# A change to a kernel

A Trainium2 kernel in Tile for eight cores. Each change is traced through the code before it is run; then its result is given, and at the end why.

## The inputs

From the reference program:

~~~python
kernel_name = 'mk_decoder_preln_d1_seqx_r2_efd7c8'
~~~

The reference program's inputs, by name, type and shape, before any split over the cores:

~~~text
x: bfloat16 [4, 1024, 512]
ctx_1024: bfloat16 [4, 1024, 512]
L0_attn_Wq: bfloat16 [512, 512]
L0_attn_bq: bfloat16 [512]
L0_attn_Wk: bfloat16 [512, 512]
L0_attn_bk: bfloat16 [512]
L0_attn_Wv: bfloat16 [512, 512]
L0_attn_bv: bfloat16 [512]
L0_attn_Wf: bfloat16 [512, 512]
L0_attn_bf: bfloat16 [512]
L0_xattn_Wq_w: bfloat16 [512, 512]
L0_xattn_Wq_b: bfloat16 [512]
L0_xattn_Wk_w: bfloat16 [512, 512]
L0_xattn_Wk_b: bfloat16 [512]
L0_xattn_Wv_w: bfloat16 [512, 512]
L0_xattn_Wv_b: bfloat16 [512]
L0_xattn_Wo_w: bfloat16 [512, 512]
L0_xattn_Wo_b: bfloat16 [512]
L0_xattn_pos_emb: bfloat16 [32, 64]
L0_ffn_ln_g: bfloat16 [512]
L0_ffn_ln_b: bfloat16 [512]
L0_ffn_bn_g: bfloat16 [512]
L0_ffn_bn_b: bfloat16 [512]
L0_ffn_bn_mean: bfloat16 [512]
L0_ffn_bn_var: bfloat16 [512]
L0_ffn_Wr: bfloat16 [512, 8]
L0_ffn_br: bfloat16 [8]
L0_ffn_W_down: bfloat16 [8, 512, 64]
L0_ffn_b_down: bfloat16 [8, 64]
L0_ffn_W_up: bfloat16 [8, 64, 512]
L0_ffn_b_up: bfloat16 [8, 512]
~~~

## The kernel

This version passes the check below.

~~~python
import numpy as np
from concourse import bass, mybir
dt = mybir.dt
OP = mybir.AluOpType
AF = mybir.ActivationFunctionType
F32, F16, BF16 = dt.float32, dt.float16, dt.bfloat16
AX = mybir.AxisListType.X
EPS = 1e-5
R32 = float(np.sqrt(32.0))
def input_shard_spec():
    return {
        "x": (("core_a", "core_b"), "hbm", None),
        "ctx_1024": (("core_a", "core_b"), None, None),
    }
def _consts():
    p = np.arange(128)
    k = np.arange(128)
    c = {}
    c["ident"] = np.eye(128)
    c["negI"] = -np.eye(128)
    col = (4 * np.arange(32)[None, :] + np.arange(4)[:, None]).reshape(128)
    c["tri"] = 0.125 * (k[:, None] >= col[None, :])
    ind = np.zeros((128, 8, 32))
    for ch in range(8):
        ind[:, ch, 0:ch] = 0.125
    c["ind"] = ind.reshape(128, 256)
    key = (512 * np.arange(2)[:, None, None] + 4 * np.arange(128)[None, None, :] + np.arange(4)[None, :, None]).reshape(1024)
    st = np.zeros((128, 1024))
    for ch in range(8):
        st[ch] = st[32 + ch] = (key // 128 == ch)
    st[64] = (1024 - key) / 8.0
    st[65] = 1536.0
    c["step"] = st
    m = np.zeros((128, 16, 8))
    m[p, (p // 4) % 16, :] = 1
    c["maskq"] = m.reshape(128, 128)
    s = np.zeros((128, 2, 32))
    s[p, 0, p // 8] = 1
    s[p, 1, 16 + p // 8] = 1
    c["sel"] = s.reshape(128, 64)
    r = np.zeros((128, 4, 128))
    r[p, p // 32, :] = (k[None, :] % 32 == p[:, None] % 32)
    c["rep"] = r.reshape(128, 512)
    f = {}
    f["thr"] = 1536.0 + 4 * np.arange(4)[None, :] + (p % 4)[:, None]
    j = p % 8
    t = (j - 2) / 4.0
    f["e2"] = np.stack([np.where(j < 7, t, 1.0), np.where(j < 7, t + 0.25, 1.0)], 1)
    f["ident8"] = np.tile(np.eye(8), (16, 1))
    f["ridx"] = np.tile(8.0 - np.arange(8), (128, 1))
    return c, f
def kernel(tc, ins, outs):
    nc = tc.nc
    V, A, G, PE, SP = nc.vector, nc.scalar, nc.gpsimd, nc.tensor, nc.sync
    out = outs[0]
    MM = PE.matmul
    from contextlib import ExitStack
    es = ExitStack()
    with es:
        cp = es.enter_context(tc.sbuf_pool(name="const", bufs=1))
        b1 = es.enter_context(tc.psum_pool(name="b1", bufs=2))
        b2 = es.enter_context(tc.psum_pool(name="b2", bufs=3))
        dram = es.enter_context(tc.tile_pool(name="dram", bufs=4, space=bass.MemoryType.DRAM))
        def ps1(dtype=F32):
            return b1.tile([128, 512 if dtype == F32 else 1024], dtype, tag="b1", name="p1")
        def ps2():
            return b2.tile([128, 1024], F32, tag="b2", name="p2")
        ch, cf = _consts()
        C = {}
        t = cp.tile([128, 128], F16, name="k_ident")
        SP.dma_start(out=t[:], in_=nc.inline_tensor(ch["ident"].astype(np.float16), name="c_ident")[:, :])
        C["ident"] = t
        xb = cp.tile([128, 4, 512], BF16, name="xb")
        xv = ins["x"][0].rearrange("(t p) n -> p t n", p=128)
        SP.dma_start(out=xb[:, 0, :], in_=xv[:, 0, :])
        def rest_consts():
            names = ["rep", "negI", "tri", "ind", "step", "maskq", "sel"]
            arr = np.concatenate([ch[n] for n in names], 1).astype(np.float16)
            kt = cp.tile(list(arr.shape), F16, name="k_pack")
            d = nc.inline_tensor(np.ascontiguousarray(arr), name="c_pack")
            A.dma_start(out=kt[:, 0:512], in_=d[:, 0:512])
            o = 0
            for n in names:
                C[n] = kt[:, o:o + ch[n].shape[1]]
                o += ch[n].shape[1]
            fn = ["thr", "e2", "ident8", "ridx"]
            farr = np.concatenate([cf[n] for n in fn], 1).astype(np.float32)
            ft = cp.tile(list(farr.shape), F32, name="k_f32")
            fd = nc.inline_tensor(np.ascontiguousarray(farr), name="c_f32")
            o = 0
            for n in fn:
                C[n] = ft[:, o:o + cf[n].shape[1]]
                o += cf[n].shape[1]
            def later():
                SP.dma_start(out=kt[:, 512:], in_=d[:, 512:])
                SP.dma_start(out=ft[:], in_=fd[:, :])
            return later
        ident = C["ident"]
        mhalf = cp.tile([128, 1], F32, name="mhalf")
        G.memset(mhalf[:], -0.5)
        def wload(name, eng):
            t = cp.tile([128, 4, 512], BF16, name="w_" + name)
            eng.dma_start(out=t[:], in_=ins[name][:, :].rearrange("(g p) n -> p g n", p=128))
            return t
        def bcast(name):
            t = cp.tile([128, 512], BF16, name="bc_" + name)
            SP.dma_start(out=t[:], in_=ins[name][None, :].to_broadcast([128, 512]))
            return t
        bnames = ["L0_attn_bq", "L0_attn_bk", "L0_xattn_Wq_b", "L0_xattn_Wk_b", "L0_ffn_ln_g", "L0_ffn_ln_b",
                  "L0_ffn_bn_g", "L0_ffn_bn_b", "L0_ffn_bn_mean", "L0_ffn_bn_var"]
        brow = cp.tile([36, 128], BF16, name="brow")
        brow0 = cp.tile([8, 128], BF16, name="brow0")
        Wq = wload("L0_attn_Wq", A)
        for i, n in enumerate(bnames[:2]):
            SP.dma_start(out=brow0[4 * i:4 * i + 4, :], in_=ins[n][:].rearrange("(g p) -> g p", p=128))
        later = rest_consts()
        Wk = wload("L0_attn_Wk", SP)
        bvp = cp.tile([128, 8, 32], BF16, name="bvp")
        for par in range(2):
            SP.dma_start(out=bvp[64 * par:64 * par + 64, :, :],
                         in_=ins["L0_attn_bv"][:].rearrange("(o c e d) -> e o c d", o=1, e=2, d=32)[par].to_broadcast([64, 8, 32]))
        for i, n in enumerate(bnames[2:]):
            SP.dma_start(out=brow[4 * i:4 * i + 4, :], in_=ins[n][:].rearrange("(g p) -> g p", p=128))
        SP.dma_start(out=brow[32:36, :], in_=ins["L0_ffn_b_down"][:, :].rearrange("(c e) h -> c e h", e=2))
        Wv = wload("L0_attn_Wv", A)
        SP.dma_start(out=xb[:, 1:4, :], in_=xv[:, 1:4, :])
        cx_nat = ins["ctx_1024"][0].rearrange("(t p) n -> p t n", p=128)
        later()
        bf = bcast("L0_attn_bf")
        xbo = bcast("L0_xattn_Wo_b")
        Wf = wload("L0_attn_Wf", SP)
        identb = cp.tile([128, 128], BF16, name="identb")
        V.tensor_copy(identb[:], ident[:])
        bcol = cp.tile([128, 44], F32, name="bcol")
        cb_ = {n: bcol[:, 4 * i:4 * i + 4] for i, n in enumerate(bnames)}
        bd = bcol[:, 40:44]
        bq8 = cb_["L0_attn_bq"]
        bk = cb_["L0_attn_bk"]
        xbq = cb_["L0_xattn_Wq_b"]
        xbk = cb_["L0_xattn_Wk_b"]
        lng, lnb = cb_["L0_ffn_ln_g"], cb_["L0_ffn_ln_b"]
        bng, bnb = cb_["L0_ffn_bn_g"], cb_["L0_ffn_bn_b"]
        bnm, bnv = cb_["L0_ffn_bn_mean"], cb_["L0_ffn_bn_var"]
        def bias0():
            pt_ = ps1(BF16)
            PE.transpose(pt_[:, 0:8], brow0[:], identb[0:8, 0:8])
            V.tensor_copy(bcol[:, 0:8], pt_[:, 0:8])
            V.tensor_scalar(bq8, bq8, 8.0, None, OP.mult)
        def bias1():
            pt_ = ps1(BF16)
            PE.transpose(pt_[:, 0:36], brow[:], identb[0:36, 0:36])
            V.tensor_copy(bcol[:, 8:44], pt_[:, 0:36])
            V.tensor_scalar(xbq, xbq, 1.0 / R32, None, OP.mult)
        work = es.enter_context(tc.sbuf_pool(name="work", bufs=2))
        small = es.enter_context(tc.sbuf_pool(name="small", bufs=4))
        def stats(x_ap):
            st = small.tile([128, 6], F32, name="st")
            mv = small.tile([128, 2], F32, name="mv")
            V.bn_stats(st[:], x_ap)
            V.bn_aggr(mv[:], st[:])
            return mv
        def rstd_of(mv):
            r = small.tile([128, 1], F32, name="rstd")
            G.tensor_scalar(r[:], mv[:, 1:2], EPS, None, OP.add)
            G.tensor_tensor(r[:], r[:], mhalf[:], OP.pow)
            return r
        def ln(x_ap, out_ap):
            mv = stats(x_ap)
            r = rstd_of(mv)
            V.tensor_scalar(out_ap, x_ap, mv[:, 0:1], r[:], OP.subtract, OP.mult)
        def ln_g(x_ap, out_ap):
            mv = stats(x_ap)
            yield
            r = rstd_of(mv)
            yield
            V.tensor_scalar(out_ap, x_ap, mv[:, 0:1], r[:], OP.subtract, OP.mult)
            yield
        def transp4(src, name):
            pt = ps1(F16)
            for g in range(4):
                PE.transpose(pt[:, 128 * g:128 * g + 128], src[:, 128 * g:128 * g + 128], ident[:])
            dst = work.tile([128, 4, 128], F16, name="zT")
            A.activation(dst[:].rearrange("p g n -> p (g n)"), pt[:, 0:512], AF.Copy)
            return dst
        KT = cp.tile([128, 4, 1024], F16, name="KT")
        Vx = cp.tile([128, 8, 512], F16, name="Vx")
        WqT = cp.tile([128, 4, 512], BF16, name="WqT")
        WoT = cp.tile([128, 4, 512], BF16, name="WoT")
        Eext = cp.tile([128, 4, 8], F16, name="Eext")
        pes = ExitStack()
        pp = pes.enter_context(tc.sbuf_pool(name="prep", bufs=1))
        cx = pp.tile([128, 8, 512], BF16, name="cx")
        A.dma_start(out=cx[:], in_=cx_nat)
        xbv = pp.tile([128, 512], BF16, name="xbv")
        SP.dma_start(out=xbv[:], in_=ins["L0_xattn_Wv_b"][None, :].to_broadcast([128, 512]))
        WkT = pp.tile([128, 4, 512], BF16, name="WkT")
        WvT = pp.tile([128, 4, 512], BF16, name="WvT")
        nats = {}
        for n in ("Wk_w", "Wq_w", "Wv_w", "Wo_w"):
            nats[n] = pp.tile([128, 4, 512], BF16, name="nat_" + n)
            (SP if n in ("Wk_w", "Wv_w") else A).dma_start(
                out=nats[n][:], in_=ins["L0_xattn_" + n][:, :].rearrange("(g p) n -> p g n", p=128))
        Ee = pp.tile([128, 80], F32, name="Ee")
        for r in range(4):
            G.dma_start(out=Ee[32 * r:32 * r + 32, 3:67], in_=ins["L0_xattn_pos_emb"][:, :])
        cxT = pp.tile([128, 4, 1024], BF16, name="cxT")
        def p_w(T, n, g):
            pt = ps1(BF16)
            for o in range(4):
                PE.transpose(pt[:, 128 * o:128 * o + 128], nats[n][:, o, 128 * g:128 * g + 128], identb[:])
            A.activation(T[:, g, :], pt[:, 0:512], AF.Copy)
        def p_cx(g):
            pt = ps1(BF16)
            for t in range(8):
                PE.transpose(pt[:, 128 * t:128 * t + 128], cx[:, t, 128 * g:128 * g + 128], identb[:])
            A.activation(cxT[:, g, :], pt[:], AF.Copy)
        def p_k(hg):
            p2 = ps2()
            for half in range(2):
                for g in range(4):
                    MM(p2[:, 512 * half:512 * half + 512], lhsT=WkT[:, g, 128 * hg:128 * hg + 128],
                       rhs=cxT[:, g, 512 * half:512 * half + 512], start=g == 0, stop=g == 3)
            A.activation(KT[:, hg, :], p2[:], AF.Identity, bias=xbk[:, hg:hg + 1])
        def p_v(c):
            b2_, kk = c // 4, c % 4
            p1 = ps1()
            for g in range(4):
                MM(p1[:], lhsT=cxT[:, g, 512 * b2_:512 * b2_ + 512].rearrange("p (b k) -> p k b", k=4)[:, kk, :],
                   rhs=WvT[:, g, :], start=g == 0, stop=g == 3)
            V.tensor_tensor(Vx[:, c, :], p1[:], xbv[:], OP.add)
        def p_e():
            V.tensor_copy(Ee[:, 0:3], Ee[:, 3:4].to_broadcast([128, 3]))
            V.tensor_copy(Ee[:, 67:80], Ee[:, 66:67].to_broadcast([128, 13]))
            Dd = pp.tile([128, 80], F32, name="Dd")
            V.memset(Dd[:], 0.0)
            V.tensor_tensor(Dd[:, 0:79], Ee[:, 1:80], Ee[:, 0:79], OP.subtract)
            bs = pp.tile([128, 4, 1], F32, name="bs")
            for a4 in range(4):
                sl = slice(32 * a4, 32 * a4 + 32)
                o = 4 * a4 + 1
                def vw(t, off, n):
                    return t[sl, off:off + 64].rearrange("p (a s) -> p a s", s=16)[:, :, 0:n]
                V.tensor_scalar(Eext[sl, :, 0:7], vw(Dd, o, 7), 4 * R32, None, OP.mult)
                V.tensor_scalar(bs[sl], vw(Ee, o, 1), R32, None, OP.mult)
            for j in range(7):
                V.scalar_tensor_tensor(bs[:], Eext[:, :, j:j + 1], -(j - 2) / 4.0, bs[:], OP.mult, OP.add)
            V.tensor_copy(Eext[:, :, 7:8], bs[:])
        from functools import partial as pf
        prep = [bias1] + [pf(p_w, WkT, "Wk_w", g) for g in range(4)] + [pf(p_cx, g) for g in range(4)]
        prep += [p_e] + [pf(p_k, 0)] + [pf(p_w, WqT, "Wq_w", g) for g in range(4)] + [pf(p_k, g) for g in (1, 2, 3)]
        prep += [pf(p_w, WvT, "Wv_w", g) for g in range(4)] + [pf(p_v, c) for c in range(8)]
        prep += [pf(p_w, WoT, "Wo_w", g) for g in range(4)]
        Wd = cp.tile([128, 4, 8, 64], BF16, name="Wd")
        Wu = cp.tile([128, 4, 512], BF16, name="Wu")
        bup = cp.tile([8, 512], BF16, name="bup")
        Wr = cp.tile([128, 4, 8], F32, name="Wr")
        brb = cp.tile([128, 8], F32, name="brb")
        bnr = cp.tile([128, 4], F32, name="bnr")
        def ffn_load():
            for g in range(4):
                A.dma_start(out=Wd[:, g, :, :], in_=ins["L0_ffn_W_down"][:, 128 * g:128 * g + 128, :].rearrange("e p h -> p e h"))
            A.dma_start(out=Wu[:], in_=ins["L0_ffn_W_up"][:, :, :].rearrange("(c e) h n -> (e h) c n", e=2))
            A.dma_start(out=bup[:], in_=ins["L0_ffn_b_up"][:, :])
            G.dma_start(out=Wr[:], in_=ins["L0_ffn_Wr"][:, :].rearrange("(g p) e -> p g e", p=128))
            G.dma_start(out=brb[:], in_=ins["L0_ffn_br"][None, :].to_broadcast([128, 8]))
            G.tensor_scalar(bnr[:], bnv[:], EPS, None, OP.add)
            G.tensor_tensor(bnr[:], bnr[:], mhalf[:].to_broadcast([128, 4]), OP.pow)
            G.tensor_tensor(bng[:], bng[:], bnr[:], OP.mult)
        x2 = cp.tile([128, 4, 512], F32, name="x2")
        hT = cp.tile([128, 4, 4, 128], F16, name="hT")
        zs = cp.tile([128, 4, 4], F32, name="zs")
        tq2 = []
        for i in range(2):
            tq2.append(cp.tile([128, 128], F16, name=f"tq{i}"))
            G.memset(tq2[i][:], 0.0)
            G.memset(tq2[i][64:66, :], 1.0)
        QTm2 = []
        for i in range(2):
            QTm2.append(cp.tile([128, 4, 128, 4], F16, name=f"QTm{i}"))
            G.memset(QTm2[i][:].rearrange("p a b c -> p (a b c)"), 0.0)
        S = {}
        qTm = cp.tile([128, 16, 128], F16, name="qTm")
        G.memset(qTm[:].rearrange("p a b -> p (a b)"), 0.0)
        def self_pre(qt):
            z0 = work.tile([128, 512], F16, name="z0", bufs=1)
            yield from ln_g(xb[:, qt, :], z0[:])
            z0T = transp4(z0, "z0T")
            yield
            if qt == 0:
                bias0()
            p1 = ps1()
            for cg in range(4):
                for g in range(4):
                    MM(p1[:, 128 * cg:128 * cg + 128], lhsT=Wq[:, g, 128 * cg:128 * cg + 128], rhs=z0T[:, g, :],
                       start=g == 0, stop=g == 3)
            qv = qTm[:].rearrange("p (g c) r -> p c g r", c=4)
            for c4 in range(4):
                sl = slice(32 * c4, 32 * c4 + 32)
                V.scalar_tensor_tensor(qv[sl, c4, :, :], p1[sl, :].rearrange("p (g r) -> p g r", g=4), 8.0,
                                       bq8[sl, :, None].to_broadcast([32, 4, 128]), OP.mult, OP.add)
            yield
            p1 = ps1()
            for cg in range(4):
                for g in range(4):
                    MM(p1[:, 128 * cg:128 * cg + 128], lhsT=Wk[:, g, 128 * cg:128 * cg + 128], rhs=z0T[:, g, :],
                       start=g == 0, stop=g == 3)
            kn = work.tile([128, 4, 128], F16, name="kn", bufs=1)
            for cg in range(4):
                A.activation(kn[:, cg, :], p1[:, 128 * cg:128 * cg + 128], AF.Identity, bias=bk[:, cg:cg + 1])
            kT = work.tile([128, 16, 128], F16, name="kT", bufs=1)
            kv = kT[:].rearrange("p (g c) r -> p c g r", c=4)
            for hf in range(2):
                yield
                p2 = ps2()
                for c2 in range(2):
                    c4 = 2 * hf + c2
                    MM(p2[:, 512 * c2:512 * c2 + 512], lhsT=C["rep"][:, 128 * c4:128 * c4 + 128],
                       rhs=kn[:].rearrange("p g r -> p (g r)"), start=True, stop=True)
                V.tensor_copy(kv[:, 2 * hf:2 * hf + 2, :, :], p2[:].rearrange("p (c g r) -> p c g r", c=2, g=4))
            yield
            p1 = ps1()
            for par in range(2):
                for i in range(2):
                    for g in range(4):
                        MM(p1[64 * par:64 * par + 64, 256 * i:256 * i + 256],
                           lhsT=z0T[:, g, 64 * i:64 * i + 64],
                           rhs=Wv[:, g, :].rearrange("p (c e d) -> p e c d", e=2, d=32)[:, par, :, :],
                           start=g == 0, stop=g == 3)
            V2 = work.tile([128, 2, 8, 32], F16, name="V2", bufs=1)
            V.tensor_tensor(V2[:], p1[:].rearrange("p (i c d) -> p i c d", i=2, d=32),
                            bvp[:, None, :, :].to_broadcast([128, 2, 8, 32]), OP.add)
            O = work.tile([128, 512], F32, name="Os", bufs=1)
            S[qt] = (z0, qTm, kT, V2, O)
        def self_post(qt):
            z0, qT, kT, V2, O = S[qt]
            V.tensor_tensor(O[:], O[:], z0[:], OP.add)
            xf = work.tile([128, 512], F32, name="xf", bufs=1)
            G.tensor_tensor(xf[:], xb[:, qt, :], bf[:], OP.add)
            c1 = work.tile([128, 512], F16, name="c1")
            yield from ln_g(O[:], c1[:])
            c1T = transp4(c1, "c1T")
            yield
            p1 = ps1()
            for g in range(4):
                MM(p1[:], lhsT=c1T[:, g, :], rhs=Wf[:, g, :], start=g == 0, stop=g == 3)
            V.tensor_tensor(x2[:, qt, :], p1[:], xf[:], OP.add)
            yield
            z1 = work.tile([128, 512], F16, name="z1", bufs=1)
            yield from ln_g(x2[:, qt, :], z1[:])
            z1T = transp4(z1, "z1T")
            yield
            p1 = ps1()
            for cg in range(4):
                for g in range(4):
                    MM(p1[:, 128 * cg:128 * cg + 128], lhsT=WqT[:, g, 128 * cg:128 * cg + 128], rhs=z1T[:, g, :],
                       start=g == 0, stop=g == 3)
            QT = work.tile([128, 4, 128], F16, name="QT")
            for cg in range(4):
                A.activation(QT[:, cg, :], p1[:, 128 * cg:128 * cg + 128], AF.Identity, bias=xbq[:, cg:cg + 1], scale=1.0 / R32)
            O = work.tile([128, 512], F16, name="O")
            S["x", qt] = (QT, O)
            yield
            yield from cross_hg(qt, 0)
        def cross_hg(qt, hg):
            QT, O = S["x", qt]
            QTm = QTm2[hg % 2]
            for h4 in range(4):
                for a4 in range(4):
                    G.tensor_copy(QTm[32 * a4:32 * a4 + 32, h4, :, a4], QT[32 * h4:32 * h4 + 32, hg, :])
                yield
            yield
            yield
            T0 = work.tile([128, 4, 16, 8], F16, name="T0")
            p1 = ps1()
            for h4 in range(4):
                for g in range(4):
                    MM(p1[:, (h4 * 4 + g) * 32:(h4 * 4 + g) * 32 + 32],
                       lhsT=QTm[:, h4, 32 * g:32 * g + 32, :].rearrange("p q a -> p (q a)"),
                       rhs=Eext[:].rearrange("p a j -> p (a j)"), start=True, stop=True)
            A.activation(T0[:].rearrange("p a b j -> p (a b j)"), p1[:], AF.Copy)
            S["T", qt, hg] = T0
            yield
        def cross_post(qt):
            QT, O = S["x", qt]
            xf = work.tile([128, 512], F32, name="xf", bufs=1)
            G.tensor_tensor(xf[:], x2[:, qt, :], xbo[:], OP.add)
            yield
            oT = transp4(O, "c1T")
            yield
            p1 = ps1()
            for g in range(4):
                MM(p1[:], lhsT=oT[:, g, :], rhs=WoT[:, g, :], start=g == 0, stop=g == 3)
            V.tensor_tensor(x2[:, qt, :], p1[:], xf[:], OP.add)
            yield
            yield from ffn_pre(qt)
        class Unit:
            def __init__(self, qt, h):
                self.qt, self.h, self.hg, self.h4 = qt, h, h // 4, h % 4
                self.QT, self.O = S["x", qt]
                self.hs = slice(32 * self.h4, 32 * self.h4 + 32)
                self.q = self.QT[self.hs, self.hg, :]
            def gates(self):
                self.th = work.tile([128, 8, 128], F16, name="th")
                for hf in range(2):
                    p1 = ps1()
                    for c in range(4):
                        k0 = 512 * hf + 128 * c
                        MM(p1[:, 128 * c:128 * c + 128], lhsT=KT[self.hs, self.hg, k0:k0 + 128], rhs=self.q,
                           start=True, stop=True)
                    A.activation(self.th[:, 4 * hf:4 * hf + 4, :].rearrange("p c q -> p (c q)"), p1[:], AF.Tanh, scale=0.5)
            def tot(self):
                self.pt = ps1()
                for c in range(7, -1, -1):
                    MM(self.pt[0:32, 0:128], lhsT=C["ind"][:, 32 * c:32 * c + 32], rhs=self.th[:, c, :], start=c == 7, stop=c == 0)
                self.tq = tq2[self.h % 2]
                A.activation(self.tq[0:32, :], self.pt[0:32, 0:128], AF.Copy)
            def lo(self):
                V.tensor_tensor(self.tq[32:64, :], self.pt[0:32, 0:128], self.tq[0:32, :], OP.subtract)
            def cumsum(self):
                pos = self.pos = ps2()
                for b_ in range(2):
                    bank = pos[:, 512 * b_:512 * b_ + 512]
                    MM(bank, lhsT=self.tq[0:66, :], rhs=C["step"][0:66, 512 * b_:512 * b_ + 512], start=True, stop=False)
                    for c in range(4):
                        MM(bank.rearrange("p (k b) -> p k b", k=4)[:, :, 32 * c:32 * c + 32], lhsT=self.th[:, 4 * b_ + c, :],
                           rhs=C["tri"], start=False, stop=c == 3)
            def anchor(self):
                self.xw = work.tile([128, 256], F16, name="xw")
                V.tensor_scalar(self.xw[:].rearrange("p (b n) -> p b n", b=2),
                                self.pos[:].rearrange("p (b n) -> p b n", b=2)[:, :, 384:512], 1551.4, None, OP.min)
                dx = dram.tile([128, 256], F16, name="dx")
                SP.dma_start(out=dx[:, :], in_=self.xw[:])
                self.xr = big.tile([128, 4, 256], F16, name="xr")
                for g in range(4):
                    SP.dma_start(out=self.xr[:, g, :], in_=dx[32 * g:32 * g + 32, None, :].to_broadcast([32, 4, 256]))
            def spread(self):
                pos = self.pos
                for i in range(2):
                    MM(pos[:, 512 * i:512 * i + 512], lhsT=C["negI"],
                       rhs=self.xw[:, None, 128 * i:128 * i + 128].to_broadcast([128, 4, 128]),
                       start=False, stop=True, skip_group_check=True)
                vx = work.tile([128, 1024], F16, name="vx")
                A.activation(vx[:], pos[:], AF.Copy)
                dr = dram.tile([128, 1024], F16, name="dr")
                SP.dma_start(out=dr[:, :], in_=vx[:])
                self.vr = big.tile([128, 8, 1024], F16, name="vr", bufs=3)
                for g in (6, 7, 0, 1, 2, 3, 4, 5):
                    SP.dma_start(out=self.vr[:, g, :], in_=dr[16 * g:16 * g + 16, None, :].to_broadcast([16, 8, 1024]))
            def tdiag(self):
                T0 = S["T", self.qt, self.hg]
                self.Td = big.tile([128, 16, 16, 8], F16, name="Td")
                for k in range(2):
                    G.tensor_tensor(self.Td[:, 8 * k:8 * k + 8, :, :],
                                    T0[:, self.h4, 8 * k:8 * k + 8, None, :].to_broadcast([128, 8, 16, 8]),
                                    C["maskq"][:, None, :].rearrange("p o (q j) -> p o q j", j=8).to_broadcast([128, 8, 16, 8]), OP.mult)
            def onehot(self):
                self.At = big.tile([128, 4, 4, 256], F16, name="At", bufs=1)
                for ah in range(4):
                    V.tensor_scalar(self.At[:, ah, :, :], self.xr[:], C["thr"][:, ah:ah + 1], None, OP.is_equal)
            def coef_mm(self, gp):
                if gp == 0:
                    self.pu = {}
                pu = self.pu[gp] = ps2()
                for g2 in range(2):
                    g = 2 * gp + g2
                    for ah in range(4):
                        for hf in range(2):
                            MM(pu[:, 512 * hf + 256 * g2:512 * hf + 256 * g2 + 256],
                               lhsT=self.Td[64 * hf:64 * hf + 64, 4 * g + ah, :, :].rearrange("p q j -> p (q j)"),
                               rhs=self.At[64 * hf:64 * hf + 64, ah, g, :], start=ah == 0, stop=ah == 3)
            def coef_out(self, gp):
                if gp == 0:
                    self.U = big.tile([128, 8, 256], F16, name="U")
                A.activation(self.U[:, 4 * gp:4 * gp + 4, :].rearrange("p (g f) b -> p f g b", f=2),
                             self.pu[gp][:].rearrange("p (f g b) -> p f g b", f=2, g=2), AF.Copy)
            def clamp(self, lo, hi):
                v = self.vr[:, lo:hi, :]
                V.tensor_scalar(v, v, C["e2"][:, 0:1], C["e2"][:, 1:2], OP.max, OP.min)
            def mul(self, E, lo, hi):
                vv = self.vr[:, lo:hi, :].rearrange("p g (c k b) -> p (g c) k b", c=2, k=4)
                uu = self.U[:, lo:hi, :].rearrange("p g (c b) -> p (g c) b", c=2)
                E.tensor_tensor(vv, vv, uu[:, :, None, :].to_broadcast([128, 2 * (hi - lo), 4, 128]), OP.mult)
            def scores(self):
                s = self.s = ps2()
                for i in range(2):
                    MM(s[:, 512 * i:512 * i + 512], lhsT=self.q,
                       rhs=KT[self.hs, self.hg, 512 * i:512 * i + 512].rearrange("p (b k) -> p k b", k=4), start=True, stop=False)
                for i in range(2):
                    for par in range(2):
                        for g4 in range(4):
                            MM(s[32 * g4:32 * g4 + 32, 512 * i:512 * i + 512], lhsT=C["sel"][:, 32 * par:32 * par + 32],
                               rhs=self.vr[:, 2 * g4 + par, 512 * i:512 * i + 512], start=False, stop=par == 1)
            def av(self):
                av = ps1()
                for c in range(8):
                    MM(av[:, 0:32], lhsT=self.PT[:, c, :], rhs=Vx[:, c, 32 * self.h:32 * self.h + 32], start=c == 0, stop=c == 7)
                A.activation(self.O[:, 32 * self.h:32 * self.h + 32], av[:, 0:32], AF.Copy, scale=self.ri[:])
            def vmax(self):
                self.nmax = small.tile([128, 1], F32, name="nmax")
                V.reduce_max(self.nmax[:], self.s[:], axis=AX, negate=True)
            def exp(self):
                self.sm = small.tile([128, 1], F32, name="sm")
                self.P = work.tile([128, 1024], F16, name="P")
                A.activation(self.P[:], self.s[:], AF.Exp, bias=self.nmax[:], accum_out=self.sm[:])
            def rinv(self):
                self.ri = small.tile([128, 1], F32, name="ri")
                V.reciprocal(self.ri[:], self.sm[:])
            def pt_mm(self):
                self.pp = ps1(F16)
                for c in range(8):
                    PE.transpose(self.pp[:, 128 * c:128 * c + 128], self.P[:, 128 * c:128 * c + 128], ident[:])
            def pt_out(self, dve=False):
                self.PT = work.tile([128, 8, 128], F16, name="PT")
                o = self.PT[:].rearrange("p c q -> p (c q)")
                if dve:
                    V.tensor_copy(o, self.pp[:])
                else:
                    A.activation(o, self.pp[:], AF.Copy)
        class SUnit(Unit):
            def __init__(self, qt, cb):
                self.cb = cb
                z0, self.qT, self.kT, self.V2, self.O = S[qt]
            def scores(self):
                s = self.s = ps2()
                for hf in range(2):
                    for i in range(2):
                        MM(s[64 * i:64 * i + 64, 512 * hf:512 * hf + 512], lhsT=self.qT[:, self.cb, 64 * i:64 * i + 64],
                           rhs=self.kT[:, 8 * hf:8 * hf + 8, 64 * i:64 * i + 64], start=True, stop=True)
            def av(self):
                av = ps1()
                for c in range(8):
                    for i in range(2):
                        MM(av[64 * i:64 * i + 64, 0:32], lhsT=self.PT[:, c, 64 * i:64 * i + 64], rhs=self.V2[:, i, c, :],
                           start=c == 0, stop=c == 7)
                A.activation(self.O[:, 32 * self.cb:32 * self.cb + 32], av[:, 0:32], AF.Copy, scale=self.ri[:])
        def ffn_pre(qt):
            mv = stats(x2[:, qt, :])
            yield
            r1 = rstd_of(mv)
            yield
            t = small.tile([128, 2], F32, name="t2")
            V.tensor_tensor(t[:, 0:1], mv[:, 1:2], r1[:], OP.mult)
            V.tensor_tensor(t[:, 0:1], t[:, 0:1], r1[:], OP.mult)
            yield
            G.tensor_scalar(t[:, 0:1], t[:, 0:1], EPS, None, OP.add)
            G.tensor_tensor(t[:, 0:1], t[:, 0:1], mhalf[:], OP.pow)
            yield
            V.tensor_tensor(t[:, 1:2], t[:, 0:1], r1[:], OP.mult)
            zh = work.tile([128, 512], F16, name="c1")
            V.tensor_scalar(zh[:], x2[:, qt, :], mv[:, 0:1], t[:, 1:2], OP.subtract, OP.mult)
            yield
            pt = ps1(F16)
            for g in range(4):
                PE.transpose(pt[:, 128 * g:128 * g + 128], zh[:, 128 * g:128 * g + 128], ident[:])
            zT = work.tile([128, 4, 128], F16, name="zT")
            for g in range(4):
                A.activation(zT[:, g, :], pt[:, 128 * g:128 * g + 128], AF.Identity, bias=lnb[:, g:g + 1], scale=lng[:, g:g + 1],
                             accum_out=zs[:, qt, g:g + 1])
            yield
            p1 = ps1()
            for ep in range(4):
                for g in range(4):
                    MM(p1[:, 128 * ep:128 * ep + 128], lhsT=Wd[:, g, 2 * ep:2 * ep + 2, :].rearrange("p e h -> p (e h)"),
                       rhs=zT[:, g, :], start=g == 0, stop=g == 3)
            for ep in range(4):
                A.activation(hT[:, qt, ep, :], p1[:, 128 * ep:128 * ep + 128], AF.Relu, bias=bd[:, ep:ep + 1])
            yield
        def nxt(g):
            if g is not None:
                next(g, None)
        def run_all(g):
            for _ in g:
                pass
        run_all(self_pre(0))
        prev = None
        for cb in range(17):
            su = None
            if cb < 16:
                su = SUnit(0, cb)
                su.scores()
                su.vmax()
                su.exp()
                su.rinv()
            if prev is not None:
                prev.pt_mm()
                prev.pt_out(cb % 3 != 2)
                prev.av()
            prev = su
            if cb == 8:
                ffn_load()
            if cb >= 1:
                for _ in range(3):
                    if prep:
                        prep.pop(0)()
        run_all(self_post(0))
        while prep:
            prep.pop(0)()
        pes.close()
        bes = ExitStack()
        big = bes.enter_context(tc.sbuf_pool(name="big", bufs=2, reuse_waits="tile"))
        run_all(self_pre(1))
        units = [(qt, h) for qt in range(4) for h in range(16)]
        N = len(units)
        us = {}
        bgs = []
        DOUBLE = (1, 3, 5, 7)
        def bg():
            for g in list(bgs):
                try:
                    next(g)
                except StopIteration:
                    bgs.remove(g)
        ET = mybir.EngineType
        with tc.manual_schedule(engines={ET.PE, ET.DVE, ET.Activation, ET.Pool}):
            for t in range(N + 5):
                qt, h = (units[t] if t < N else (4, t - N))
                u0, u1, u2, u3, u4 = [None] * 5
                if t < N:
                    u0 = us[t] = Unit(qt, h)
                u1, u2, u3, u4 = [us.get(t - k) for k in (1, 2, 3, 4)]
                sa = sb = None
                if qt < 3:
                    if h < 12:
                        k = h + sum(1 for d in DOUBLE if d < h)
                        sa = SUnit(qt + 1, k)
                        if h in DOUBLE:
                            sb = SUnit(qt + 1, k + 1)
                    elif h == 12:
                        bgs.append(self_post(qt + 1))
                        if qt < 2:
                            bgs.append(self_pre(qt + 2))
                if t < N and h % 4 == 1 and h < 12:
                    bgs.append(cross_hg(qt, h // 4 + 1))
                if u1:
                    u1.cumsum()
                if u3:
                    u3.mul(G, 6, 7)
                    u3.mul(G, 7, 8)
                bg()
                if u4:
                    u4.scores()
                if u1:
                    u1.anchor()
                if u3:
                    u3.clamp(0, 3)
                if u0:
                    u0.gates()
                if u4:
                    u4.vmax()
                if sa:
                    sa.scores()
                    sa.vmax()
                if u2:
                    u2.onehot()
                if u1:
                    u1.spread()
                if u4:
                    u4.exp()
                if u0:
                    u0.tot()
                bg()
                if sa:
                    sa.exp()
                if u3:
                    u3.clamp(3, 6)
                if sb:
                    sb.scores()
                if u4:
                    u4.pt_mm()
                if u0:
                    u0.lo()
                if u3:
                    u3.mul(V, 0, 2)
                if sb:
                    sb.vmax()
                if u4:
                    u4.pt_out()
                if u2:
                    u2.coef_mm(0)
                if sa:
                    sa.pt_mm()
                    sa.pt_out()
                if sb:
                    sb.exp()
                if u3:
                    u3.mul(V, 2, 4)
                bg()
                if u4:
                    u4.rinv()
                    u4.av()
                if sa:
                    sa.rinv()
                if u2:
                    u2.coef_mm(1)
                    u2.coef_out(0)
                if sb:
                    sb.pt_mm()
                    sb.pt_out()
                if u1:
                    u1.tdiag()
                if u3:
                    u3.mul(V, 4, 6)
                if u2:
                    u2.clamp(6, 8)
                if sa:
                    sa.av()
                if u2:
                    u2.coef_out(1)
                if sb:
                    sb.rinv()
                    sb.av()
                bg()
                if t >= 4 and (t - 4) % 16 == 15:
                    bgs.append(cross_post((t - 4) // 16))
            while bgs:
                bg()
        bes.close()
        big = es.enter_context(tc.sbuf_pool(name="tail", bufs=1))
        mine = big.tile([128, 4], F32, name="mine")
        V.tensor_tensor(mine[:], zs[:, 0, :], zs[:, 1, :], OP.add)
        V.tensor_tensor(mine[:], mine[:], zs[:, 2, :], OP.add)
        V.tensor_tensor(mine[:], mine[:], zs[:, 3, :], OP.add)
        every = big.tile([128, 8, 4], F32, name="every")
        with tc.collective(replica_groups=[list(range(8))], shared_outs=[every[:]], sems=1) as cc:
            (recv,) = cc.sems
            cc.remote_dma_broadcast_einops(every[:], mine[:], remote_sem=recv, repeat="R p f -> S p R f")
            cc.wait_inc(recv, 16, acquire=[every[:]])
        pid = V.partition_id()
        pb = V.snap((pid >> 1) * 2) if False else (pid // 2) * 2
        zm = big.tile([128, 4], F32, name="zm")
        pr = big.tile([128, 2, 4], F32, name="pr")
        V.tensor_copy(pr[:], every[:, bass.ds(pb, 2), :])
        V.tensor_tensor(zm[:], pr[:, 0, :], pr[:, 1, :], OP.add)
        V.scalar_tensor_tensor(zm[:], zm[:], 1.0 / 1024, bnm[:], OP.mult, OP.subtract)
        V.tensor_tensor(zm[:], zm[:], bng[:], OP.mult)
        V.tensor_tensor(zm[:], zm[:], bnb[:], OP.add)
        p1 = ps1()
        for g in range(4):
            MM(p1[:, 0:8], lhsT=zm[:, g:g + 1].to_broadcast([128, 128]), rhs=Wr[:, g, :], start=g == 0, stop=g == 3)
        lg = big.tile([128, 8], F32, name="lg")
        V.tensor_tensor(lg[:], p1[:, 0:8], brb[:], OP.add)
        nm = big.tile([128, 1], F32, name="nm")
        V.reduce_max(nm[:], lg[:], axis=AX, negate=True)
        V.tensor_scalar(lg[:], lg[:], nm[:], None, OP.add)
        ex = big.tile([128, 8], F32, name="ex")
        sme = big.tile([128, 1], F32, name="sme")
        A.activation(ex[:], lg[:], AF.Exp, accum_out=sme[:])
        gate = big.tile([128, 1], F32, name="gate")
        V.reciprocal(gate[:], sme[:])
        eq = big.tile([128, 8], F32, name="eq")
        V.scalar_tensor_tensor(eq[:], lg[:], 0.0, C["ridx"], OP.is_equal, OP.mult)
        mi = big.tile([128, 1], F32, name="mi")
        V.reduce_max(mi[:], eq[:], axis=AX)
        ohg = big.tile([128, 8], F32, name="ohg")
        V.tensor_scalar(ohg[:], eq[:], mi[:], gate[:], OP.is_equal, OP.mult)
        sc = big.tile([128, 4], F32, name="sc")
        V.tensor_copy(sc[0:64, :], ohg[0:64, 0:8:2])
        V.tensor_copy(sc[64:128, :], ohg[64:128, 1:8:2])
        Ws = big.tile([128, 4, 512], BF16, name="Ws")
        for ep in range(4):
            (V if ep < 2 else G).tensor_scalar(Ws[:, ep, :], Wu[:, ep, :], sc[:, ep:ep + 1], None, OP.mult)
        dg = big.tile([8, 8], F32, name="dg")
        V.tensor_tensor(dg[:], ohg[0:8, :], C["ident8"][0:8, :], OP.mult)
        og = big.tile([8, 1], F32, name="og")
        V.reduce_max(og[:], dg[:], axis=AX)
        ogb = big.tile([8, 128], F16, name="ogb")
        V.tensor_copy(ogb[:], og[:].to_broadcast([8, 128]))
        res = big.tile([128, 4, 512], BF16, name="res")
        allr = [big.tile([128, 8, 512], BF16, name=f"allr{q}") for q in range(4)]
        ov = out[:, :, :].rearrange("b (f t p) n -> t p (b f) n", f=2, p=128)
        for qt in range(4):
            p1 = ps1()
            MM(p1[:], lhsT=ogb[:], rhs=bup[:], start=True, stop=False)
            for ep in range(4):
                MM(p1[:], lhsT=hT[:, qt, ep, :], rhs=Ws[:, ep, :], start=False, stop=ep == 3)
            V.tensor_tensor(res[:, qt, :], p1[:], x2[:, qt, :], OP.add)
        with tc.collective(replica_groups=[list(range(8))], shared_outs=[a_[:] for a_ in allr], sems=4) as cc:
            for qt in range(4):
                cc.remote_dma_broadcast_einops(allr[qt][:], res[:, qt, :], remote_sem=cc.sems[qt], repeat="R p n -> S p R n")
            for qt in range(4):
                cc.wait_inc(cc.sems[qt], 16, acquire=[allr[qt][:]])
        for qt in range(4):
            (SP if qt % 2 == 0 else A).dma_start(out=ov[qt], in_=allr[qt][:])
~~~

## The check

Each version is built for the chip and then run in the instruction-level simulator with its race detector on. The run must end, and the outputs must be finite and agree with the reference within bounds. A version can fail by a data race, a semaphore race, a deadlock, NaN or inf, wrong values, a read of memory that it has not written, or a refusal by the build. The simulator fills memory that was never written with NaN and refuses most reads of bytes that still belong to an earlier tile. Tile gives a tile its slot at its first write; tiles of one tag take their slots in the order in which the code first writes them, while other ready work may be reordered; a deadlock over slots is found when the kernel is built.

## Change 1, to the kernel above

~~~diff
--- before.py
+++ after.py
@@ -31,9 +31,9 @@
     st[64] = (1024 - key) / 8.0
     st[65] = 1536.0
     c["step"] = st
-    m = np.zeros((128, 16, 8))
-    m[p, (p // 4) % 16, :] = 1
-    c["maskq"] = m.reshape(128, 128)
+    m = np.zeros((128, 4, 16))
+    m[p, (p // 8) % 4, :] = 1
+    c["maskq"] = m.reshape(128, 64)
     s = np.zeros((128, 2, 32))
     s[p, 0, p // 8] = 1
     s[p, 1, 16 + p // 8] = 1
@@ -42,7 +42,7 @@
     r[p, p // 32, :] = (k[None, :] % 32 == p[:, None] % 32)
     c["rep"] = r.reshape(128, 512)
     f = {}
-    f["thr"] = 1536.0 + 4 * np.arange(4)[None, :] + (p % 4)[:, None]
+    f["thr"] = 1536.0 + 8 * np.arange(2)[None, :] + (p % 8)[:, None]
     j = p % 8
     t = (j - 2) / 4.0
     f["e2"] = np.stack([np.where(j < 7, t, 1.0), np.where(j < 7, t + 0.25, 1.0)], 1)
@@ -186,7 +186,7 @@
         Vx = cp.tile([128, 8, 512], F16, name="Vx")
         WqT = cp.tile([128, 4, 512], BF16, name="WqT")
         WoT = cp.tile([128, 4, 512], BF16, name="WoT")
-        Eext = cp.tile([128, 4, 8], F16, name="Eext")
+        Eext = cp.tile([128, 8, 8, 2], F16, name="Eext")
         pes = ExitStack()
         pp = pes.enter_context(tc.sbuf_pool(name="prep", bufs=1))
         cx = pp.tile([128, 8, 512], BF16, name="cx")
@@ -200,7 +200,7 @@
             nats[n] = pp.tile([128, 4, 512], BF16, name="nat_" + n)
             (SP if n in ("Wk_w", "Wv_w") else A).dma_start(
                 out=nats[n][:], in_=ins["L0_xattn_" + n][:, :].rearrange("(g p) n -> p g n", p=128))
-        Ee = pp.tile([128, 80], F32, name="Ee")
+        Ee = pp.tile([128, 96], F32, name="Ee")
         for r in range(4):
             G.dma_start(out=Ee[32 * r:32 * r + 32, 3:67], in_=ins["L0_xattn_pos_emb"][:, :])
         cxT = pp.tile([128, 4, 1024], BF16, name="cxT")
@@ -230,21 +230,21 @@
             V.tensor_tensor(Vx[:, c, :], p1[:], xbv[:], OP.add)
         def p_e():
             V.tensor_copy(Ee[:, 0:3], Ee[:, 3:4].to_broadcast([128, 3]))
-            V.tensor_copy(Ee[:, 67:80], Ee[:, 66:67].to_broadcast([128, 13]))
-            Dd = pp.tile([128, 80], F32, name="Dd")
+            V.tensor_copy(Ee[:, 67:96], Ee[:, 66:67].to_broadcast([128, 29]))
+            Dd = pp.tile([128, 96], F32, name="Dd")
             V.memset(Dd[:], 0.0)
-            V.tensor_tensor(Dd[:, 0:79], Ee[:, 1:80], Ee[:, 0:79], OP.subtract)
-            bs = pp.tile([128, 4, 1], F32, name="bs")
-            for a4 in range(4):
-                sl = slice(32 * a4, 32 * a4 + 32)
-                o = 4 * a4 + 1
-                def vw(t, off, n):
-                    return t[sl, off:off + 64].rearrange("p (a s) -> p a s", s=16)[:, :, 0:n]
-                V.tensor_scalar(Eext[sl, :, 0:7], vw(Dd, o, 7), 4 * R32, None, OP.mult)
-                V.tensor_scalar(bs[sl], vw(Ee, o, 1), R32, None, OP.mult)
+            V.tensor_tensor(Dd[:, 0:95], Ee[:, 1:96], Ee[:, 0:95], OP.subtract)
+            bs = pp.tile([128, 8, 2, 1], F32, name="bs")
+            Ev = Eext[:].rearrange("p a j h -> p a h j")
+            for a in range(8):
+                o = 4 * a + 1
+                def vw(t, n):
+                    return t[:, o:o + 64].rearrange("p (a s) -> p a s", s=32)[:, :, 0:n]
+                V.tensor_scalar(Ev[:, a, :, 0:7], vw(Dd, 7), 4 * R32, None, OP.mult)
+                V.tensor_scalar(bs[:, a], vw(Ee, 1), R32, None, OP.mult)
             for j in range(7):
-                V.scalar_tensor_tensor(bs[:], Eext[:, :, j:j + 1], -(j - 2) / 4.0, bs[:], OP.mult, OP.add)
-            V.tensor_copy(Eext[:, :, 7:8], bs[:])
+                V.scalar_tensor_tensor(bs[:], Ev[:, :, :, j:j + 1], -(j - 2) / 4.0, bs[:], OP.mult, OP.add)
+            V.tensor_copy(Ev[:, :, :, 7:8], bs[:])
         from functools import partial as pf
         prep = [bias1] + [pf(p_w, WkT, "Wk_w", g) for g in range(4)] + [pf(p_cx, g) for g in range(4)]
         prep += [p_e] + [pf(p_k, 0)] + [pf(p_w, WqT, "Wq_w", g) for g in range(4)] + [pf(p_k, g) for g in (1, 2, 3)]
@@ -274,10 +274,6 @@
             tq2.append(cp.tile([128, 128], F16, name=f"tq{i}"))
             G.memset(tq2[i][:], 0.0)
             G.memset(tq2[i][64:66, :], 1.0)
-        QTm2 = []
-        for i in range(2):
-            QTm2.append(cp.tile([128, 4, 128, 4], F16, name=f"QTm{i}"))
-            G.memset(QTm2[i][:].rearrange("p a b c -> p (a b c)"), 0.0)
         S = {}
         qTm = cp.tile([128, 16, 128], F16, name="qTm")
         G.memset(qTm[:].rearrange("p a b -> p (a b)"), 0.0)
@@ -363,21 +359,16 @@
             yield from cross_hg(qt, 0)
         def cross_hg(qt, hg):
             QT, O = S["x", qt]
-            QTm = QTm2[hg % 2]
+            p1 = ps1()
             for h4 in range(4):
-                for a4 in range(4):
-                    G.tensor_copy(QTm[32 * a4:32 * a4 + 32, h4, :, a4], QT[32 * h4:32 * h4 + 32, hg, :])
-                yield
-            yield
-            yield
-            T0 = work.tile([128, 4, 16, 8], F16, name="T0")
-            p1 = ps1()
-            for h4 in range(4):
-                for g in range(4):
-                    MM(p1[:, (h4 * 4 + g) * 32:(h4 * 4 + g) * 32 + 32],
-                       lhsT=QTm[:, h4, 32 * g:32 * g + 32, :].rearrange("p q a -> p (q a)"),
-                       rhs=Eext[:].rearrange("p a j -> p (a j)"), start=True, stop=True)
-            A.activation(T0[:].rearrange("p a b j -> p (a b j)"), p1[:], AF.Copy)
+                MM(p1[:, 128 * h4:128 * h4 + 128], lhsT=QT[32 * h4:32 * h4 + 32, hg, :],
+                   rhs=Eext[32 * h4:32 * h4 + 32].rearrange("p a j h -> p (a j h)"), start=True, stop=True)
+            T0n = work.tile([128, 8, 4, 16], F16, name="T0n", bufs=1)
+            A.activation(T0n[:], p1[:].rearrange("p (h a m) -> p a h m", h=4, a=8), AF.Copy)
+            d0 = dram.tile([128, 512], F16, name="d0")
+            SP.dma_start(out=d0[:, :], in_=T0n[:].rearrange("p a h m -> p (a h m)"))
+            T0 = work.tile([128, 8, 4, 16], F16, name="T0")
+            SP.dma_start(out=T0[:].rearrange("p g h m -> p g (h m)"), in_=d0[:, :].rearrange("(g q) (a m) -> (q a) g m", q=16, a=8))
             S["T", qt, hg] = T0
             yield
         def cross_post(qt):
@@ -430,9 +421,9 @@
                                 self.pos[:].rearrange("p (b n) -> p b n", b=2)[:, :, 384:512], 1551.4, None, OP.min)
                 dx = dram.tile([128, 256], F16, name="dx")
                 SP.dma_start(out=dx[:, :], in_=self.xw[:])
-                self.xr = big.tile([128, 4, 256], F16, name="xr")
-                for g in range(4):
-                    SP.dma_start(out=self.xr[:, g, :], in_=dx[32 * g:32 * g + 32, None, :].to_broadcast([32, 4, 256]))
+                self.xr = big.tile([128, 8, 256], F16, name="xr")
+                for g in range(8):
+                    SP.dma_start(out=self.xr[:, g, :], in_=dx[16 * g:16 * g + 16, None, :].to_broadcast([16, 8, 256]))
             def spread(self):
                 pos = self.pos
                 for i in range(2):
@@ -444,35 +435,32 @@
                 dr = dram.tile([128, 1024], F16, name="dr")
                 SP.dma_start(out=dr[:, :], in_=vx[:])
                 self.vr = big.tile([128, 8, 1024], F16, name="vr", bufs=3)
-                for g in (6, 7, 0, 1, 2, 3, 4, 5):
+                for g in (4, 5, 6, 7, 0, 1, 2, 3):
                     SP.dma_start(out=self.vr[:, g, :], in_=dr[16 * g:16 * g + 16, None, :].to_broadcast([16, 8, 1024]))
             def tdiag(self):
                 T0 = S["T", self.qt, self.hg]
-                self.Td = big.tile([128, 16, 16, 8], F16, name="Td")
-                for k in range(2):
-                    G.tensor_tensor(self.Td[:, 8 * k:8 * k + 8, :, :],
-                                    T0[:, self.h4, 8 * k:8 * k + 8, None, :].to_broadcast([128, 8, 16, 8]),
-                                    C["maskq"][:, None, :].rearrange("p o (q j) -> p o q j", j=8).to_broadcast([128, 8, 16, 8]), OP.mult)
+                self.Td = big.tile([128, 8, 4, 16], F16, name="Td")
+                G.tensor_tensor(self.Td[:], T0[:, :, self.h4, None, :].to_broadcast([128, 8, 4, 16]),
+                                C["maskq"][:, None, :].rearrange("p o (q m) -> p o q m", m=16).to_broadcast([128, 8, 4, 16]), OP.mult)
             def onehot(self):
-                self.At = big.tile([128, 4, 4, 256], F16, name="At", bufs=1)
-                for ah in range(4):
+                self.At = big.tile([128, 2, 8, 256], F16, name="At", bufs=1)
+                for ah in range(2):
                     V.tensor_scalar(self.At[:, ah, :, :], self.xr[:], C["thr"][:, ah:ah + 1], None, OP.is_equal)
             def coef_mm(self, gp):
                 if gp == 0:
                     self.pu = {}
                 pu = self.pu[gp] = ps2()
-                for g2 in range(2):
-                    g = 2 * gp + g2
-                    for ah in range(4):
-                        for hf in range(2):
-                            MM(pu[:, 512 * hf + 256 * g2:512 * hf + 256 * g2 + 256],
-                               lhsT=self.Td[64 * hf:64 * hf + 64, 4 * g + ah, :, :].rearrange("p q j -> p (q j)"),
-                               rhs=self.At[64 * hf:64 * hf + 64, ah, g, :], start=ah == 0, stop=ah == 3)
+                for g4 in range(4):
+                    g = 4 * gp + g4
+                    for ah in range(2):
+                        for r in range(4):
+                            sl = slice(32 * r, 32 * r + 32)
+                            MM(pu[sl, 256 * g4:256 * g4 + 256], lhsT=self.Td[sl, g, :, :].rearrange("p q (j h) -> p h (q j)", h=2)[:, ah, :],
+                               rhs=self.At[sl, ah, g, :], start=ah == 0, stop=ah == 1)
             def coef_out(self, gp):
                 if gp == 0:
                     self.U = big.tile([128, 8, 256], F16, name="U")
-                A.activation(self.U[:, 4 * gp:4 * gp + 4, :].rearrange("p (g f) b -> p f g b", f=2),
-                             self.pu[gp][:].rearrange("p (f g b) -> p f g b", f=2, g=2), AF.Copy)
+                A.activation(self.U[:, 4 * gp:4 * gp + 4, :].rearrange("p g b -> p (g b)"), self.pu[gp][:], AF.Copy)
             def clamp(self, lo, hi):
                 v = self.vr[:, lo:hi, :]
                 V.tensor_scalar(v, v, C["e2"][:, 0:1], C["e2"][:, 1:2], OP.max, OP.min)
@@ -634,15 +622,15 @@
                 if u1:
                     u1.cumsum()
                 if u3:
-                    u3.mul(G, 6, 7)
-                    u3.mul(G, 7, 8)
+                    for g in range(4, 8):
+                        u3.mul(G, g, g + 1)
                 bg()
                 if u4:
                     u4.scores()
                 if u1:
                     u1.anchor()
                 if u3:
-                    u3.clamp(0, 3)
+                    u3.clamp(0, 2)
                 if u0:
                     u0.gates()
                 if u4:
@@ -662,7 +650,7 @@
                 if sa:
                     sa.exp()
                 if u3:
-                    u3.clamp(3, 6)
+                    u3.clamp(2, 4)
                 if sb:
                     sb.scores()
                 if u4:
@@ -698,10 +686,8 @@
                     sb.pt_out()
                 if u1:
                     u1.tdiag()
-                if u3:
-                    u3.mul(V, 4, 6)
                 if u2:
-                    u2.clamp(6, 8)
+                    u2.clamp(4, 8)
                 if sa:
                     sa.av()
                 if u2:
~~~

### Trace

**1. Hunks in order.**
- `maskq` becomes [128, 4, 16], set at `(p // 8) % 4`.
- `thr` becomes 1536 + 8·ah + p%8, two columns.
- `Eext` becomes [128, 8, 8, 2]. `Ee` and `Dd` widen to 96, `bs` becomes [128, 8, 2, 1], and `p_e` is rewritten.
- `QTm2` and its memsets are removed.
- `cross_hg` becomes four K=32 matmuls into one `ps1` tile (one bank), a copy to `T0n`, and a trip through DRAM tile `d0` into `T0` [128, 8, 4, 16].
- `xr` becomes [128, 8, 256], loaded by eight DMAs. The `vr` load order changes.
- `Td` becomes [128, 8, 4, 16] and `At` [128, 2, 8, 256]. `coef_mm` uses 32-row pieces, and `coef_out` becomes a flat copy.
- GpSimd takes `mul` for groups 4..7. The clamps become 0..2, 2..4 and 4..8. `mul(V, 4, 6)` goes.

**2. `p_e` bounds and meaning.** Do the wider views stay inside written bytes? For a=7, o=29 and the slice is 29:93, within 96. Segment h=1, j=6 is element 29+32+6=67. `Ee[:, 67:96]` is filled with 29 columns, and `Dd[:, 0:95]` is written after a full memset. The element for (a, h, j) is position 32h+4a+1+j, so the bin is 8h+a. The old bin was 4·a_hi+a4 with position 16·a_hi+4·a4+1+j, the same 16 bins. `Ev[:, a, :, 0:7]` is [128, 2, 7], as is `vw(Dd, 7)`. `bs[:, a]` and `vw(Ee, 1)` are both [128, 2, 1]. All four 32-partition blocks hold d = p%32, because the four `G.dma_start` copies replicate `pos_emb`. Slot j=7 is written from `bs` by the last copy, so all 128 columns of `Eext` are written.

**3. `cross_hg` data path.** Column 128·h4+16a+2j+h of `p1` holds q·E for head h4. The activation reads `p (h a m) -> p a h m` with a=8, m=16, and `T0n` is [128, 8, 4, 16]: shapes agree. In `d0` a row is 512 elements with a stepping 64. The load `(g q) (a m) -> (q a) g m` has q step 512 = 8·64, so (q a) merges into a step of 64 with 128 entries. g steps 8192 and m runs 64. `T0` partition p = 8q+a receives group g, matching `p g (h m)`. Store and load both go through Tile tiles, so the load waits for the store's completion. The Trainium skill's DMA page requires exactly a completion wait for a read of what an earlier DMA wrote.

**4. `T0` slots.** The generator now writes at its first `bg()`. `work` has two slots. hg=1 is written at h=1. hg=2 at h=5 takes the slot of hg=0, whose last `tdiag` (unit 3 as u1) is at h=4. hg=3 at h=9 takes hg=1's slot, last read at h=8. `self_post` starts at h=12, and its eleventh step, the `cross_hg` body, falls at h=14, third `bg()`. hg=2's last read was at h=12. Each reuse follows the last reader in program order.

**5. `ps1` slots in the manual schedule.** Could an earlier `cross_hg` land between `tot` and `lo`, where `self.pt` holds one of two slots? At h=1, 5, 9 it runs in the first `bg()`, before `gates`. For hg=0 it runs in the third `bg()`, after `lo` and `pt_out`. Neither window holds a `ps1` tile, and the new one is drained by the next activation. No cycle arises.

**6. Coefficient path.** `xr` partition is 8q+rep for 16-row group g. The load covers g=0..7 with rows 16g..16g+15, last 112..127. `thr` tests 1536+8ah+a; the maximum 1551 is ah=1, a=7, kept by the `min` at 1551.4. `Td[:, g, q, m]` is `T0` masked where q = (p//8)%4. For r=0, K is partitions 0..31 = (4 queries, 8 a). lhsT `p q (j h) -> p h (q j)` has q step 16 = 8·2, giving 32 columns of step 2. The output is partitions 32r+8q+j, matching `vr` and `e2`. For gp=1, g4=3, r=3: g=7, columns 768:1024, partitions 96..127. `coef_out` then copies 1024 columns to `U[:, 4:8]`.

**7. Accumulation flags in `coef_mm`.** Does a `start` destroy an open group? In quadrant r of bank 0 the order is g4=0 ah=0 (start), g4=0 ah=1, then g4=1 ah=0 (start). The first group is finished by then, and the Trainium skill's PSUM page says `first_mm` clears bits over a bank × quadrant and leaves data. Groups in other quadrants are independent. Sums are right.

**8. Clamp and multiply coverage.** Groups 4..7 are clamped at u2 and multiplied by GpSimd in the next trip. Groups 0,1 and 2,3 are clamped at u3 before `mul(V, 0, 2)` and `mul(V, 2, 4)`. All eight are handled once before `scores` at u4.

**9. Space.** `xr` adds 4096 bytes over two slots, `T0n` 1024, `Eext` 192. `Td` saves 6144 and `QTm` 8192. The total falls.

**10. Row tiles in `cross_hg`.** The loop issues:
`MM(p1[:, 128 * h4:128 * h4 + 128], lhsT=QT[32 * h4:32 * h4 + 32, hg, :], ...)`.
For h4=0,1,2,3 the operands start at partitions 0, 32, 64, 96, so these are four different row tiles. Each has M=128, so each writes all four quadrants, and columns 0..511 of `p1` are one 2 KiB bank. Does anything order them? The instructions sit back to back on TensorE with no reader between. The skill's TensorE page says matmuls on different row groups run concurrently, starting about 4 ns apart. Completing in program order does not stop their writes from overlapping. The skill's PSUM page says two TensorE writes from different row tiles of one tiling mode into one bank × quadrant raise the collision, with an error at four or more fp32 columns; here there are 128. Tile gives two TensorE instructions queue order only, which does not cover different row tiles. The suspicion stays open.

**11. Did the earlier code have such a pair?** The old `cross_hg` used K=128 from `QTm`. The old `coef_mm` had row tiles at 0 and 64, but sent them to `512 * hf`, separate banks. `gates` stays on one `hs` per tile. In `scores` the K=32 product is followed by K=128 ones, which need the same rows. The new access is therefore of a new kind.

**12. `coef_mm` again.** Row tile r writes quadrant r of a shared bank. The measured collision concerns one bank × quadrant, while the vendor's wording forbids different row tiles in one bank. This is weaker than step 10.

**13. Weighing.** Values, slots, coverage and space hold. The fault is the four row tiles writing one bank in all quadrants, first met in `cross_hg(0, 0)` inside `run_all(self_post(0))`, and repeated for every head group. The printed lines do not show whether the simulator models concurrency between row tiles, which leaves a real chance of a pass. The forecast is a PSUM bank conflict at `cross_hg`, with the shared bank in `coef_mm` second.

Verdict before the run: it fails with a data race (chance of passing: 42 in 100).

### Result

The version failed with a data race.

~~~text
concourse.bass_interp.WorkerRaceCondition: Worker process crashed during simulation: 1 (exit code 1), 2 (exit code 1), 3 (exit code 1), 4 (exit code 1), 5 (exit code 1), 6 (exit code 1), 7 (exit code 1), 8 (exit code 1)
Worker 1 raised bass_rust.PsumBankConflict: PSUM bank conflict (core 0): PE WRITE(p1_1280) and the earlier PE WRITE(p1_1280) both use PSUM bank 0, partitions 0-31, and nothing orders them: the earlier instruction is PE instruction #1390 and engine PE is only synchronized with PE instructions through #1388. PSUM collision: two Tensor Engine matmuls from different row tiles (stationary operands at SBUF partitions 0 and 32, tiling mode 32x128) write the same PSUM bank quadrant (partitions 0-127 and 0-127) without ordering. The PE array runs different row tiles of one tiling mode concurrently; on  [cut]
Prior Instruction I-1281 :  PE Matmult out=[dt.float32@p1_1280_set:[[512, 128], [1, 128]]] in=[dt.float16@Eext_158_set:[[128, 32], [1, 128]], dt.float16@QT_1274_set:[[512, 32], [1, 128]]] start_tensor_calc=True stop_tensor_calc=True tile_size=(32, 128) tile_position=(0, 0) ldweights=False  layer=timed_kernel
Current Instruction I-1282 :  PE Matmult out=[dt.float32@p1_1280_set+128:[[512, 128], [1, 128]]] in=[dt.float16@Eext_158_set+4096:[[128, 32], [1, 128]], dt.float16@QT_1274_set+16384:[[512, 32], [1, 128]]] start_tensor_calc=True stop_tensor_calc=True tile_size=(32, 128) tile_position=(32, 0) ldweights=False  layer=timed_kernel
Prior Instruction Traceback:
File "kernel.py", line 583, in kernel
run_all(self_post(0))
File "kernel.py", line 560, in run_all
for _ in g:
File "kernel.py", line 359, in self_post
yield from cross_hg(qt, 0)
File "kernel.py", line 364, in cross_hg
MM(p1[:, 
~~~

## Trying a fix

Step 10 found it: I-1281 at tile_position (0, 0) and I-1282 at (32, 0) are the h4 = 0 and 1 products into `p1_1280`. The message is cut. One K=128 product over block-diagonal E rows removes every row tile and needs no extra bank.

~~~diff
--- before.py
+++ after.py
@@ -188,4 +188,5 @@
         WoT = cp.tile([128, 4, 512], BF16, name="WoT")
         Eext = cp.tile([128, 8, 8, 2], F16, name="Eext")
+        Eblk = cp.tile([128, 4, 128], F16, name="Eblk")
         pes = ExitStack()
         pp = pes.enter_context(tc.sbuf_pool(name="prep", bufs=1))
@@ -246,4 +247,7 @@
                 V.scalar_tensor_tensor(bs[:], Ev[:, :, :, j:j + 1], -(j - 2) / 4.0, bs[:], OP.mult, OP.add)
             V.tensor_copy(Ev[:, :, :, 7:8], bs[:])
+            V.memset(Eblk[:], 0.0)
+            for r in range(4):
+                V.tensor_copy(Eblk[32 * r:32 * r + 32, r, :], Eext[32 * r:32 * r + 32].rearrange("p a j h -> p (a j h)"))
         from functools import partial as pf
         prep = [bias1] + [pf(p_w, WkT, "Wk_w", g) for g in range(4)] + [pf(p_cx, g) for g in range(4)]
@@ -361,7 +365,5 @@
             QT, O = S["x", qt]
             p1 = ps1()
-            for h4 in range(4):
-                MM(p1[:, 128 * h4:128 * h4 + 128], lhsT=QT[32 * h4:32 * h4 + 32, hg, :],
-                   rhs=Eext[32 * h4:32 * h4 + 32].rearrange("p a j h -> p (a j h)"), start=True, stop=True)
+            MM(p1[:], lhsT=QT[:, hg, :], rhs=Eblk[:].rearrange("p h m -> p (h m)"), start=True, stop=True)
             T0n = work.tile([128, 8, 4, 16], F16, name="T0n", bufs=1)
             A.activation(T0n[:], p1[:].rearrange("p (h a m) -> p a h m", h=4, a=8), AF.Copy)
~~~

One matmul now fills the bank, so no second row tile can meet it. Column block h4 keeps only rows 32·h4 to 32·h4+31; the other rows multiply finite `QT` by zero. `Eblk` adds 1024 bytes per partition, less than the removed `QTm` freed. The remaining risk is `coef_mm`, where row tiles share a bank in different quadrants, and whatever the first stop hid. The message speaks of a bank quadrant, which favours a pass. Chance of passing: 82 in 100.

The patched version passed the check.

The run confirms the cause and the patch together; it did not test the hunks apart, and the patched version was not run on a chip. The patch cures the fault and gives up only the four separate products. "removes every row tile" holds for `cross_hg` alone: `coef_mm` still runs row tiles at `sl = slice(32 * r, 32 * r + 32)`, each writing its own quadrant, which the check accepts.

## Why change 1 failed

The deciding rule is in the message and on the Trainium skill's PSUM page: row tiles of one tiling mode run concurrently, so two of them may not write one bank × quadrant unordered. Before the change, each product in `cross_hg` took one head at full height, and the zeros in `QTm` kept the four `a4` blocks of `Eext` apart within it, so `cross_hg` had no second row tile.

A chip would be harmed: that page reports error 1004 at four or more fp32 columns per matmul, a bound that these writes exceed.

The trace in hindsight. Steps 10 and 13 decided it and hold: the first named the pair, the second its first occurrence. Step 13 left open whether the simulator models row tiles running together; the message settles that it does.

The new `p_e`, the DRAM route of `T0` and the 32-row `coef_mm` remain in the patched version, whose run supports steps 2, 3 and 6 on values.

The second suspect, step 12, also remains there, and the checker accepts it. The vendor's sentence forbids different row tiles in one bank, while the measured collision is per bank × quadrant, so the chip question stays open; not run there.

To carry over. When matmuls take their operands from different row tiles of one tiling mode, as the 32-row operands at different start partitions do here, check that no two of them write the same PSUM bank and quadrant without a wait or an explicit drain. Disjoint columns and queue order on TensorE do not separate them.
